# A change to a kernel

A Trainium2 kernel in Tile. Each change is traced through the code before it is run; then its result is given, and at the end why.

## The inputs

From the reference program:

~~~python
kernel_name = 'mk_conv_preact_d2_conv_nchw64_e1c7c7'
def setup_inputs(seed: int = 0):
    np.random.seed(seed)
    _w = jnp.asarray
    def _rec_inputs():
        import jax
        import jax.numpy as jnp
        _gk = jax.random.key(seed)
        x = -0.0006537 + 1.001 * jax.random.normal(jax.random.fold_in(_gk, 1), (4, 64, 96, 96), jnp.float32)
        return x
    x = _rec_inputs()
    def _L0_conv_setup():
        import jax, jax.numpy as jnp
        import numpy as np
        key = jax.random.key(seed)
        ks = jax.random.split(key, 10)
        B, C, H, W = (4, 64, 96, 96)
        C8 = C // 8
        R = C // 16
        s = 0.05
        return {'x': jax.random.normal(ks[0], (B, C, H, W), dtype=jnp.float32), 'wq': jax.random.normal(ks[1], (C8, C), dtype=jnp.float32) * s, 'bq': jnp.zeros((C8,), dtype=jnp.float32), 'wk': jax.random.normal(ks[2], (C8, C), dtype=jnp.float32) * s, 'bk': jnp.zeros((C8,), dtype=jnp.float32), 'wv': jax.random.normal(ks[3], (C, C), dtype=jnp.float32) * s, 'bv': jnp.zeros((C,), dtype=jnp.float32), 'ca_w1': jax.random.normal(ks[4], (R, C), dtype=jnp.float32) * s, 'ca_w2': jax.random.normal(ks[5], (C, R), dtype=jnp.float32) * s}
    _L0_conv_all = _L0_conv_setup()
    _L0_conv_in = {k: v for k, v in _L0_conv_all.items() if k in ('wq', 'bq', 'wk', 'bk', 'wv', 'bv', 'ca_w1', 'ca_w2', )}
    del _L0_conv_all
    def _L1_conv_setup():
        import jax, jax.numpy as jnp
        import numpy as np
        key = jax.random.key(seed)
        ks = jax.random.split(key, 5)
        B, C_in, C_out, H, W, k = (16, 64, 64, 256, 256, 16)
        scale = 1.0 / (C_in * C_out)
        return {'u': jax.random.normal(ks[0], (B, C_in, H, W), dtype=jnp.float32), 'W_pos_re': scale * jax.random.normal(ks[1], (C_in, C_out, k, k), dtype=jnp.float32), 'W_pos_im': scale * jax.random.normal(ks[2], (C_in, C_out, k, k), dtype=jnp.float32), 'W_neg_re': scale * jax.random.normal(ks[3], (C_in, C_out, k, k), dtype=jnp.float32), 'W_neg_im': scale * jax.random.normal(ks[4], (C_in, C_out, k, k), dtype=jnp.float32)}
    _L1_conv_all = _L1_conv_setup()
    _L1_conv_in = {k: v for k, v in _L1_conv_all.items() if k in ('W_pos_re', 'W_pos_im', 'W_neg_re', 'W_neg_im', )}
    del _L1_conv_all
    return {
        "x": x,
        "L0_conv_wq": _L0_conv_in["wq"],
        "L0_conv_bq": _L0_conv_in["bq"],
        "L0_conv_wk": _L0_conv_in["wk"],
        "L0_conv_bk": _L0_conv_in["bk"],
        "L0_conv_wv": _L0_conv_in["wv"],
        "L0_conv_bv": _L0_conv_in["bv"],
        "L0_conv_ca_w1": _L0_conv_in["ca_w1"],
        "L0_conv_ca_w2": _L0_conv_in["ca_w2"],
        "L1_conv_W_pos_re": _L1_conv_in["W_pos_re"],
        "L1_conv_W_pos_im": _L1_conv_in["W_pos_im"],
        "L1_conv_W_neg_re": _L1_conv_in["W_neg_re"],
        "L1_conv_W_neg_im": _L1_conv_in["W_neg_im"],
    }
~~~

## The kernel

This version passes the check below. Parts that the changes do not touch are left out, as marked.

~~~python
from contextlib import ExitStack
import concourse.bass as bass
import concourse.tile as tile
from concourse import mybir
from concourse._compat import with_exitstack
F32 = mybir.dt.float32
F32R = mybir.dt.float32r
AF = mybir.ActivationFunctionType
ALU = mybir.AluOpType
AX = mybir.AxisListType
PSUM = bass.MemoryType.PSUM
P = 128
B, C, H, W = 4, 64, 96, 96
N = H * W
NPAIR = B // 2
C8 = C // 8
R = C // 16
KW = 16
KH = 32
NB = 512
NBLK = N // NB
NCH = N // P
TILES = 2 * NCH
SIZE, HEAD = 7, 4
DIRECT = 12
AHEAD = 6 * SIZE
ALL = NPAIR * NBLK * TILES
ENGINES = {mybir.EngineType.PE, mybir.EngineType.Activation, mybir.EngineType.DVE}
LAG = 8
SIDE = 4
U = KH * KW * 4
UPAD = 4 * SIDE
STRIP = 8 * W
SQ = 32
NSQ = H // SQ
NSTRIP = N // STRIP
ADDED = (6, 8, 10)
GN_EPS = 1e-5
QK = 4 * C8
FIRST = {"wq": P, "wk": P, "wv": C + 2 * C8, "pav": P, "bq": 1, "bk": 1, "low": 2, "nhalf": 1,
         "bv": P, "bqk": 2 * C8}
SECOND = {"w1": 2 * R, "w2": P, "ident": P, "fw": 2 * KW, "fh": 4 * KH, "gh": 2 * H, "gw": 4 * W}
PLACE, _at = {}, 0
for _name, _n in {**FIRST, **SECOND}.items():
    PLACE[_name] = slice(_at, _at + _n)
    _at += _n
NCONST = _at
NFIRST = sum(FIRST.values())
NSLOT = 6
NLATE = 3 * NSQ * P
@with_exitstack
def tile_kernel(ctx: ExitStack, tc: tile.TileContext, x, cst, late, spec, out):
    nc = tc.nc
    xf = x.rearrange("b c h w -> (b c) (h w)")
    outf = out.rearrange("b c h w -> (b c) (h w)")
    const = ctx.enter_context(tc.tile_pool(name="const", bufs=1))
    xpool = ctx.enter_context(tc.tile_pool(name="xpool", bufs=1))
    small = ctx.enter_context(tc.tile_pool(name="small", bufs=2))
    dram = ctx.enter_context(tc.tile_pool(name="dram", bufs=1, space=bass.MemoryType.DRAM))
    cs = const.tile([P, NCONST], F32, tag="cs", name="cs")
    xs = []
    for p in range(NPAIR):
        xt = xpool.tile([P, N], F32, tag=f"x{p}", name=f"x{p}")
        for s in range(9):
            parts = 2 if p == 0 and s == 8 else 1
            for i in range(parts):
                cols = bass.ts(parts * s + i, N // 9 // parts)
                nc.sync.dma_start(xt[:, cols], xf[bass.ts(p, P), cols])
        if p == 0:
            nc.sync.dma_start(cs[:, :NFIRST], cst[:, :NFIRST])
        xs.append(xt)
    nc.sync.dma_start(cs[:, NFIRST:], cst[:, NFIRST:])
    vT = xpool.tile([P, NCH, P], F32, tag="vT", name="vT")
    def named(name, rows=P):
        return cs[:rows, PLACE[name]]
    pav, nhalf, low_sb, ident = named("pav"), named("nhalf"), named("low"), named("ident")
    turn = [0]
    def evacuate(dst, src):
        turn[0] ^= 1
        if turn[0]:
            nc.vector.tensor_copy(dst, src)
        else:
            nc.scalar.copy(dst, src)
    def group_stats(stats, bank, name):
        mv = small.tile([P, 2], F32, tag=f"mv_{name}", name=f"mv_{name}", bufs=1)
        mr = small.tile([P, 2], F32, tag=f"mr_{name}", name=f"mr_{name}")
        t = small.tile([P, 1], F32, tag="t", name=f"t_{name}")
        def first():
            nc.vector.bn_aggr(mv, stats.rearrange("p s k -> p (s k)"))
        def second():
            pm = bank(f"pm_{name}")
            nc.tensor.matmul(pm[:, 0:1], pav, mv[:, 0:1], start=True, stop=True)
            nc.vector.tensor_copy(mr[:, 0:1], pm[:, 0:1])
            d = small.tile([P, 1], F32, tag="d", name=f"d_{name}")
            nc.vector.tensor_tensor(d, mv[:, 0:1], mr[:, 0:1], ALU.subtract)
            nc.vector.scalar_tensor_tensor(t, d, d, mv[:, 1:2], ALU.mult, ALU.add)
        def third():
            pv = bank(f"pv_{name}")
            last = nc.tensor.matmul(pv[:, 0:1], pav, t, start=True, stop=True)
            ve = small.tile([P, 1], F32, tag="ve", name=f"ve_{name}")
            nc.vector.tensor_scalar(ve, pv[:, 0:1], GN_EPS, None, ALU.add)
            nc.gpsimd.tensor_tensor(mr[:, 1:2], ve, nhalf, ALU.pow)
            return last
        return mr, [first, second, third], mv
    def normalize(dst, src, mr):
        nc.vector.tensor_scalar(dst, src, mr[:, 0:1], mr[:, 1:2], ALU.subtract, ALU.mult)
    class Layer1:
        def __init__(self, p, gate, bank, move, queues):
            self.p, self.gate, self.bank, self.move, self.queues = p, gate, bank, move, queues
            self.vd = dram.tile([KH, 32, KW * C], F32, tag=f"vd{p}", name=f"vd_{p}")
            self.vt = None
        def combine(self, s, old):
            cols = bass.ts(s, STRIP)
            nc.vector.scalar_tensor_tensor(xs[self.p][:, cols], xs[self.p][:, cols], self.gate,
                                           old, ALU.mult, ALU.add)
        def spread(self, mr):
            p = self.p
            self.rs = small.tile([P, 3, 2], F32, tag="rs", name=f"rs_{p}")
            pr = self.bank(f"pr_{p}")
            for b in range(2):
                for part in range(2):
                    self.last = nc.tensor.matmul(pr[bass.ts(part, C), bass.ts(b, 2)],
                                                 ident[:, bass.ts(b, C)], mr,
                                                 start=True, stop=True)
            v = pr[:, :4].rearrange("q (b t) -> q t b", t=2)
            m = small.tile([P, 2], F32, tag="m", name=f"m_{p}")
# ... lines 127 to 130 left out
        def constant_mode(self):
            for part in range(2):
                rows = bass.ts(part, C)
                at = self.ut[rows, 2 * part:2 * part + 2]
                nc.vector.tensor_tensor(at, at, self.rs[rows, 2, :], ALU.add)
        def mix(self, q, half):
            pv = self.bank(f"pv_{self.p}_{q}_{half}")
            for k in range(2):
                kw = half * 2 + k
                for g in range(4):
                    at = ((4 * q + g) * KW + SIDE * kw) * 4
                    self.last = nc.tensor.matmul(
                        pv[bass.ts(g, 32), :].rearrange("q (n k o) -> q n k o", n=SIDE, o=C)[
                            :, :, k, :],
                        self.ut[:, at:at + 32],
                        self.wts[4 * q + g].rearrange("q (n k o) -> q n k o", n=SIDE, o=C)[
                            :, :, kw, :], start=True, stop=True)
            vm = self.vms[q].rearrange("q (n m) -> q n m", n=SIDE)
            self.move(vm[:, :, bass.ts(half, 2 * C)], pv.rearrange("q (n m) -> q n m", n=SIDE))
            if half == 0:
                return
            if q < KH // 4 - 1 and self.p == 1:
                self.queues[q % 2].dma_start(
                    self.vd[4 * q:4 * q + 4].rearrange("h s m -> (h s) m"), self.vms[q])
            else:
                for g in (0, 2, 3, 1):
                    stored = self.queues[min(g, 2)].dma_start(
                        self.vd[4 * q + g, :4 * SIDE], self.vms[q][32 * g:32 * g + 4 * SIDE, :])
            if self.p == 0 and q in (5, 7):
                self.back(q)
            elif q == 7:
                with tc.issue_after(stored.ins):
                    self.back(5)
                self.back(7)
        def back(self, q):
            if self.vt is None:
                self.vt = self.place_of_vt()
            row, M = 32 * KW * C, KW // SIDE * C
            first = KH // 2 * (q == 7)
            for b in range(2):
                for slot in range(2):
                    to = 64 * b + 32 * slot + first
                    of = self.vd[first, 2 * slot + b, :]
                    of = bass.AP(tensor=of.tensor, offset=of.offset,
                                 ap=[[row, 16], [4 * KW * C + M, SIDE], [1, M]])
                    self.queues[1 if q == 5 else 2 * slot].dma_start(
                        self.vt[to:to + 16, :].rearrange("h (n m) -> h n m", n=SIDE), of)
    class Hidden(Layer1):
        def __init__(self, p, gate, bank, move, work):
            super().__init__(p, gate, bank, move, (nc.sync,) * 3)
            self.work = work
            self.stats = small.tile([P, 2 * NSTRIP, 6], F32, tag="stats1", name=f"stats1_{p}")
            self.olds, self.xts, self.ah = {}, {}, None
            self.xd = dram.tile([NSTRIP, P, STRIP], F32, tag=f"xd{p}", name=f"xd_{p}")
            self.ad = dram.tile([H, 2 * KW, P], F32, tag=f"ad{p}", name=f"ad_{p}")
            self.zd = dram.tile([H, 2 * KW, 2, C], F32, tag=f"zd{p}", name=f"zd_{p}")
        def more_room(self):
            room = self.work.tile([P, 2 * KW * P], F32, tag="ah", name=f"room_{self.p}")
            rooms = [room[:, bass.ts(i, KW * C)] for i in range(4)]
            self.wts = (self.wts + rooms[:3]) * (KH // 8)
            self.place_of_vt = lambda: rooms[3]
        def fetch(self, s):
            p = self.p
            self.olds[s] = self.work.tile([P, STRIP], F32, tag="old", bufs=2, name=f"old_{p}_{s}")
            nc.sync.dma_start(self.olds[s], xf[bass.ts(p, P), bass.ts(s, STRIP)])
        def result(self, s, x1d):
            cols, old = bass.ts(s, STRIP), self.olds[s]
            if s + 1 < NSTRIP:
                self.fetch(s + 1)
            self.combine(s, old)
            nc.sync.dma_start(x1d[:, cols], xs[self.p][:, cols])
            nc.vector.transpose(old, xs[self.p][:, cols])
            nc.sync.dma_start(self.xd[s], old)
            for i in (2 * s, 2 * s + 1):
                nc.vector.bn_stats(self.stats[:, i, :], xs[self.p][:, bass.ts(i, STRIP // 2)])
        def turned(self, s):
            self.xts[s] = self.work.tile([W, STRIP // W * P], F32, tag="xT", bufs=2,
                                         name=f"xT_{self.p}_{s}")
            for n in range(NSQ):
                nc.sync.dma_start(
                    self.xts[s][bass.ts(n, SQ), :].rearrange("w (h k c) -> w h k c", k=4, c=SQ),
                    self.xd[s].rearrange("(k w) (h n c) -> n w h k c", k=4, n=NSQ, c=SQ)[n])
        def stats_steps(self):
            mr, steps, _ = group_stats(self.stats, self.bank, f"l1_{self.p}")
            return steps + [lambda: self.spread(mr)]
        def along_w(self, m):
            pa = self.bank(f"pa_{self.p}_{m}")
            for g in range(4):
                nc.tensor.matmul(pa[bass.ts(g, 2 * KW), :], named("fw", W),
                                 self.xts[2 * m + g // 2][:, bass.ts(g % 2, NB)],
                                 start=True, stop=True)
            ae = self.work.tile([P, NB], F32, tag="ae", bufs=2, name=f"ae_{self.p}_{m}")
            self.move(ae, pa)
            if self.ah is None:
                self.ah = self.work.tile([P, 2 * KW * P], F32, tag="ah", name=f"ah_{self.p}")
            for g in range(4):
                nc.sync.dma_start(
                    self.ad[16 * m + 4 * g:16 * m + 4 * g + 4].rearrange("i k c -> k i c"),
                    ae[bass.ts(g, 2 * KW), :].rearrange("k (i c) -> k i c", c=P))
            rows = bass.ts(m, 16)
            nc.sync.dma_start(self.ah[rows, :],
                                     self.ad[rows].rearrange("h k c -> h (k c)"))
        def along_h(self, b):
            ah = self.ah.rearrange("h (s k b c) -> h s k b c", k=KW, b=2, c=C)
            u = self.ut[:, :U].rearrange("q (h k n s b) -> q n k h s b", h=KH, n=SIDE, s=2, b=2)
            if b == 0:
                nc.vector.memset(self.ut[:, U:], 0.0)
            pu = self.bank(f"pu_{self.p}_{b}")
            fh = named("fh", H)
            for s in range(2):
                for part in range(2):
                    first = KH * (2 - s - part)
                    for k in range(2):
                        nc.tensor.matmul(pu[bass.ts(2 * part + k, SQ), :], fh[:, first:first + KH],
                                         ah[:H, s, :, b, bass.ts(k, SQ)],
                                         start=(s == 0), stop=(s == 1))
            t = self.work.tile([P, NB], F32, tag="ae", bufs=2, name=f"t_{self.p}_{b}")
            nc.vector.transpose(t, pu)
            t = t.rearrange("q (n k h) -> q n k h", n=SIDE, h=KH)
            lo, hi = slice(0, C), slice(C, P)
            nc.vector.tensor_scalar(u[:, :, :, :, 0, b], t, self.rs[:, 0, b:b + 1], None, ALU.mult)
# ... lines 252 to 255 left out
        def weights(self, rows):
            for h in rows:
                nc.sync.dma_start(self.wts[h], spec[h])
        def back_h(self, e, half):
            first = e * KW + half * (KW // 2)
            ks = slice(first, first + KW // 2)
            pz = self.banks(2)
            for b in range(2):
                rows = bass.ts(b, 2 * KH)
                nc.tensor.matmul(pz[:H, b, :], named("gh")[rows, bass.ts(e, H)],
                                 self.vt[rows, bass.ts(half, KW // 2 * C)], start=True, stop=True)
            for b in range(2):
                zt = self.work.tile([P, NB], F32, tag="ae", bufs=2, name=f"zt_{self.p}_{b}_{first}")
# ... lines 269 to 271 left out
            for j in range(4):
                nc.sync.dma_start(
                    self.z[32 * j + first:32 * j + first + KW // 2, :, :],
                    self.zd[j::4, ks, :, :].rearrange("h k b o -> k h (b o)"))
        def back_w(self, s, x1d):
            cols = bass.ts(s, STRIP)
            old = self.work.tile([P, STRIP], F32, tag="old", bufs=2, name=f"x1_{self.p}_{s}")
            nc.sync.dma_start(old, x1d[:, cols])
            py = self.banks(2)
            for i in range(2):
                for r in range(2):
                    rows, at = bass.ts(r, C), bass.ts(r, 2 * W)
                    for b in range(2):
                        nc.tensor.matmul(py[bass.ts(b, C), r, bass.ts(i, 2 * W)],
                                         self.z[rows, 2 * s + i, bass.ts(b, C)],
                                         named("gw")[rows, at], start=True, stop=True)
            o = old.rearrange("p (i r m) -> p i r m", i=2, r=2)
            nc.vector.tensor_tensor(
                o, py[:, :, :4 * W].rearrange("p r (i m) -> p i r m", i=2), o, ALU.add)
            nc.sync.dma_start(outf[bass.ts(self.p, P), cols], old)
    with tc.tile_pool(name="work", bufs=1) as work, \
            tc.tile_pool(name="kv", bufs=1) as kvp, \
            tc.tile_pool(name="q", bufs=2) as qp, \
            tc.tile_pool(name="att", bufs=1) as attp, \
            tc.tile_pool(name="ps_s", bufs=1, space=PSUM) as ps_s:
        banks = ps_s.tile([P, 8, NB], F32, tag="banks", name="banks")
        spare = [0]
        at = attp.tile([P, 14, NB], F32, tag="at", name="at")
        kT = kvp.tile([P, NBLK, 2, P], F32R, tag="kT", name="kT")
        split = [dram.tile([NBLK, QK, 3, NB], F32, tag=f"qk{p}", name=f"qk_{p}") for p in range(NPAIR)]
        stage = work.tile([P, 2 * KW * P], F32, tag="ah", name="stage").rearrange(
            "p (s m) -> p s m", m=NB // 2)
        def bank_a(name):
            return banks[:, spare[0], :]
        projected = [None]
        attended = [None]
        mark = [None]
        def low_or_high(dst, u, h, is_low):
            mark[0] = nc.vector.scalar_tensor_tensor(dst, h.bitcast(F32), is_low, u,
                                                     ALU.mult, ALU.add)
        def key_matmuls(p, s, side=0):
            pp = bank_a(f"pk_{p}_{s}")[:, bass.ts(side, NB // 2)]
            for e in range(2):
                cols = bass.ts(e, P // 2)
                projected[0] = nc.tensor.matmul(
                    pp[cols, :], named("wk")[:, cols],
                    xs[p][:, bass.ts(2 * s + e, NB // 2)], start=True, stop=True)
            return pp
        def key_splits(p, s, pp, ahead=False):
            shape = [P, NB // 2]
            u = qp.tile(shape, F32, tag="turned", name=f"full_k_{p}_{s}")
            h = qp.tile(shape, F32R, tag="t", name=f"high_k_{p}_{s}", bufs=1)
            if ahead:
                both(u, h, pp, named("bk"))
            else:
                nc.vector.tensor_scalar(u, pp, named("bk"), None, ALU.add)
                nc.vector.tensor_copy(h, u)
            low_or_high(kT[:, s, :, :], u.rearrange("p (m h) -> p h m", h=2),
                        h.rearrange("p (m h) -> p h m", h=2), low_sb[:, 1:2])
        def both(u, h, pp, bias):
            nc.scalar.activation(u, pp, AF.Identity, bias=bias)
            nc.vector.tensor_copy(h, u)
        def keys(p, s):
            key_splits(p, s, key_matmuls(p, s))
        def values_of(p, s, width=C + 2 * C8):
# ... lines 337 to 347 left out
            def values():
                for b in range(2):
                    nc.vector.tensor_tensor(
                        vT[:, 4 * s:4 * s + 4, bass.ts(b, C)].rearrange(
                            "p (h a) m -> p a h m", h=2),
                        pp[:, b, :, :C].rearrange("p (a h) m -> p a h m", h=2),
                        named("bv")[:, :C].unsqueeze(1).unsqueeze(1).to_broadcast([P, 2, 2, C]),
                        ALU.add)
            if width == C:
                return values
            u = qp.tile([P, 2, 4, 2 * C8], F32, tag="u", name=f"u_{p}_{s}")
# ... lines 359 to 364 left out
            def rest():
                t = qp.tile([P, 3, 2, 2, QK], F32R, tag="t", name=f"t_{p}_{s}", bufs=1)
# ... lines 367 to 376 left out
                turned = qp.tile([P, 3, 2, NB // 8], F32, tag="turned", name=f"turned_{p}_{s}")
# ... lines 378 to 385 left out
        def known_keys(p, s):
            come = stage[:, s % 16, :]
            for r in range(4):
                nc.gpsimd.dma_start(come[bass.ts(r, QK), :],
                                    split[p][s][:, r % 2, bass.ts(r // 2, NB // 2)])
            return lambda: nc.vector.tensor_copy(
                kT[:, s, :, :], come.rearrange("p (m h) -> p h m", h=2))
        def queries(p, n):
            q = qp.tile([P, NB], F32R, tag="q", name=f"q_{p}_{n}")
            for i in range(8):
                nc.sync.dma_start(
                    q[bass.ts(i, QK // 2), :].bitcast(F32),
                    split[p][n][bass.ts(i // 2 % 2, QK // 2), 2, :])
            return q
        def first_queries():
            pq = bank_a("pq_first")
            projected[0] = nc.tensor.matmul(pq, named("wq"), xs[0][:, :NB], start=True, stop=True)
            q = qp.tile([P, NB], F32R, tag="q", name="q_first")
            def splits():
                qu, qh = at[:, 12, :], at[:, 13, :].bitcast(F32R)
                both(qu, qh, pq, named("bq"))
                low_or_high(q, qu, qh, low_sb[:, 0:1])
            return q, splits
        def energies(t):
            for i in range(total[t] - sizes[t], total[t]):
                r = 32 * (i % 4)
                nc.tensor.matmul(banks[:, bank_of(i), :],
                                 kT[r:r + 32, i % TILES // 8, i // 4 % 2, :],
                                 ask[i // TILES][r:r + 32, :], start=True, stop=True)
        def bank_of(i):
            return order[burst[i]][i - total[burst[i]] + sizes[burst[i]]]
        def parts(t):
            head = heads[t]
            for lo, part in ((0, order[t][:head]), (head, order[t][head:])):
                if part:
                    yield 7 * (t % 2) + lo, min(part), len(part)
        def place(i):
            of, bank, _ = next(p for p in parts(burst[i]) if p[1] <= bank_of(i) < p[1] + p[2])
            return of + bank_of(i) - bank
        def sigmoids(t):
            for of, bank, n in parts(t):
                nc.scalar.activation(at[:, of:of + n, :], banks[:, bank:bank + n, :], AF.Sigmoid)
        def values_times(t):
            h = done[t - 1] if t else 0
            while h < done[t]:
                n = 1 if h % 2 or h + 1 == done[t] else 2
                yield h // 2, slice(h % 2 * NB // 2, (h % 2 + n) * NB // 2)
                h += n
# ... lines 434 to 448 left out
        def stats_of(p):
            stats = small.tile([P, NBLK, 6], F32, tag="stats", name=f"stats0_{p}")
            mr, steps, mv = group_stats(stats, bank_a, f"l0_{p}")
            each = [lambda s=s: nc.vector.bn_stats(stats[:, s, :], xs[p][:, bass.ts(s, NB)])
                    for s in range(NBLK)]
            norm = [lambda s=s: normalize(xs[p][:, bass.ts(s, NB)], xs[p][:, bass.ts(s, NB)], mr)
                    for s in range(NBLK)]
            return each + steps, norm, mv
        sums = [small.tile([P, NBLK], F32, tag=f"sums{p}", name=f"sums_{p}") for p in range(2)]
        maxs = [small.tile([P, NBLK], F32, tag=f"maxs{p}", name=f"maxs_{p}") for p in range(2)]
        def after(p):
            f = small.tile([P, 2], F32, tag="f", name=f"f_{p}")
            hid = small.tile([2 * R, 2], F32, tag="hid", name=f"hid_{p}")
            gate = small.tile([P, 1], F32, tag="gate", name=f"gate_{p}")
            def means():
                tot = small.tile([P, 1], F32, tag="tot", name=f"tot_{p}")
                nc.vector.tensor_reduce(tot, sums[p], AX.X, ALU.add)
                nc.vector.tensor_scalar(f[:, 0:1], tot, 1.0 / N, None, ALU.mult)
                nc.vector.tensor_reduce(f[:, 1:2], maxs[p], AX.X, ALU.max)
            def hidden():
                ph = bank_a(f"ph_{p}")
                nc.tensor.matmul(ph[:2 * R, 0:2], named("w1"), f, start=True, stop=True)
                nc.vector.tensor_scalar(hid, ph[:2 * R, 0:2], 0.0, None, ALU.max)
            def gates():
                pg = bank_a(f"pg_{p}")
                projected[0] = nc.tensor.matmul(pg[:, 0:2], named("w2", 2 * R), hid,
                                                start=True, stop=True)
                gsum = small.tile([P, 1], F32, tag="gsum", name=f"gsum_{p}")
                nc.vector.tensor_reduce(gsum, pg[:, 0:2], AX.X, ALU.add)
                nc.scalar.activation(gate, gsum, AF.Sigmoid)
            return gate, [means, hidden, gates], f
        def warm(s, n=NB // 2):
            nc.tensor.matmul(banks[:, 7, :n], xs[0][:, s * NB:s * NB + P], xs[0][:, s * NB:s * NB + n],
                             start=True, stop=True)
        table = small.tile([P, 1], F32, tag="t", name="table")
# ... lines 484 to 514 left out
        def end(t, step):
            ends.setdefault(t, []).append(step)
        def arrive(t, p, s):
            come = []
            end(t, lambda: come.append(known_keys(p, s)))
            end(t + (2 if p == 0 else 6), lambda: come[0]())
        chain, ready, started = [], [0], [0]
        def follow(own, step, wait=1, since=0):
            chain.append((own, step, wait, since))
        early = []
        def fetch():
            held = xpool.tile([P, N], F32, tag="x0", name="w_early")
            early.extend(held[:, bass.ts(i, KW * C)] for i in range(9))
            for i, w in enumerate(early):
                nc.gpsimd.dma_start(w, spec[NSLOT + i])
        def second_layer(first):
            gate, steps, _ = after(0)
            end(first, steps[0])
            for step in steps[1:]:
                follow(True, step, 2)
            l1 = Hidden(0, gate, bank_a, lambda dst, src: nc.vector.tensor_copy(dst, src), work)
            l1.banks = lambda n: banks[:, spare[0]:spare[0] + n, :]
            x1d = dram.tile([P, N], F32, tag="x1", name="x1d")
            end(first + 3, lambda: l1.fetch(0))
            for s in range(NSTRIP):
                end(first + 7 + 6 * s, lambda s=s: l1.result(s, x1d))
                end(first + 9 + 6 * s, lambda s=s: l1.turned(s))
            for m in range(H // 16):
                follow(True, lambda m=m: l1.along_w(m), 1, 22 + 12 * m)
            stats = l1.stats_steps()
            follow(None, stats[0])
            for step in stats[1:]:
                follow(True, step, 2)
            def workspace():
                ws = xpool.tile([P, N], F32, tag="x0", name="ws")
                l1.ut = ws[:, :U + UPAD]
                rows = [ws[:, U + UPAD + KW * C * i:U + UPAD + KW * C * (i + 1)]
                        for i in range(6)]
                l1.wts = rows[:5]
                l1.vms = [rows[5]] * (KH // 4)
                l1.z = ws[:, U + UPAD:U + UPAD + 3072].rearrange("q (h m) -> q h m", m=P)
                l1.weights(range(5))
            def more_room():
                l1.more_room()
                l1.weights(range(5, 8))
                l1.constant_mode()
            def mixing(q, half):
                l1.mix(q, half)
                if half and q + 2 < KH // 4:
                    l1.weights(range(4 * q + 8, 4 * q + 12))
            follow(None, workspace)
            for b in range(2):
                follow(True, lambda b=b: l1.along_h(b), 2)
            follow(None, more_room)
            for q in range(KH // 4):
                for half in range(2):
                    follow(True, lambda q=q, half=half: mixing(q, half), 2)
            for i in range(4):
                follow(2, lambda i=i: l1.back_h(i // 2, i % 2), 4 if i else 7)
            for s in range(NSTRIP):
                follow(2, lambda s=s: l1.back_w(s, x1d), 4 if s else 9)
            follow(None, fetch, 30)
# ... lines 577 to 583 left out
        def bank_order(few, odd, n):
            if way < 0:
                odd = not odd
            if few:
                a = [4, 5, 6, 3, 2, 1]
            elif n == HEAD:
                a = [4, 5, 6, 7, 3, 2, 1] if odd else [3, 4, 5, 6, 2, 1, 0]
            else:
                a = [5, 6, 7, 4, 3, 2, 1] if odd else [4, 5, 6, 3, 2, 1, 0]
                if way > 0 and n:
                    a[4:] = a[:3:-1]
            return a if way > 0 else [7 - bank for bank in a]
# ... lines 596 to 666 left out
        T = len(sizes)
# ... lines 668 to 672 left out
        with tc.manual_schedule(engines=ENGINES):
# ... lines 674 to 678 left out
            for t in range(T):
# ... lines 680 to 689 left out
                at_work = next((i for i in range(old, len(items)) if sum(
                    c.stop - c.start for _, c in items[:i]) >= heads[min(t + 1, T - 1)] * NB // 2), len(items))
                attend(items[old:at_work])
                i, put_by = 0, []
                for size, step in together.get(t, ()):
                    spare[0] = min(order[t + 1][i:i + size])
                    i += size
                    put_by += [step() or (lambda: None)]
                attend(items[at_work:])
                for step in put_by:
# ... lines 700 to 707 left out
        with tc.issue_after(attended[0].ins):
            for n in (NB, NB // 2):
                nc.tensor.matmul(banks[:, 3, :n], cs[:, :P], cs[:, :n], start=True, stop=True)
        for step in steps:
            step()
    with tc.tile_pool(name="tail", bufs=1, reuse_waits="tile") as tail, \
            ExitStack() as banks:
        def psum(name, bufs=1):
            return banks.enter_context(
                tc.tile_pool(name=name, bufs=bufs, space=PSUM, reuse_waits="tile"))
        def place_of(tag, name):
            return tail.tile([P, KW * C], F32, tag=tag, name=name)
        def weight(tag, h):
            wts[h] = place_of(tag, f"w_{h}")
            nc.gpsimd.dma_start(wts[h], spec[h])
        wts = {NSLOT + i: w for i, w in enumerate(early)}
        for h in range(NSLOT - 4):
            weight(f"w{h}", h)
        lc = tail.tile([P, NLATE], F32, tag="late", name="lc")
        nc.gpsimd.dma_start(lc, late)
        fw = lc[:, :NSQ * P]
        fh = lc[:, NSQ * P:3 * NSQ * P].rearrange("q (s m) -> q s m", s=2)
        w_mid = tail.tile([P, 4 * KW * C], F32, tag="z", name="w_mid")
        for i in range(4):
            wts[NSLOT - 4 + i] = w_mid[:, bass.ts(i, KW * C)]
            nc.gpsimd.dma_start(wts[NSLOT - 4 + i], spec[NSLOT - 4 + i])
        def occupy(n, behind, pool):
            pd = pool.tile([P, NB], F32, tag="idle", bufs=1, name=f"idle_{behind.ins.name}")
            with tc.issue_after(behind.ins):
                for _ in range(n):
                    nc.tensor.matmul(pd, cs[:, :P], cs[:, :NB], start=True, stop=True)
        small_bank = psum("ps_m")
        l1 = Layer1(1, gate, lambda name: small_bank.tile([P, NB], F32, tag="m", name=name),
                    evacuate, (nc.sync, nc.gpsimd, nc.scalar))
        l1.wts = wts
        occupy(4, projected[0], small_bank)
        x1 = xs[1]
        mr, steps, mv = group_stats(None, l1.bank, "l1_1")
        nc.vector.scalar_tensor_tensor(mv[:, 0:1], f[:, 0:1], gate, mv1[:, 0:1], ALU.mult, ALU.add)
        less = small.tile([P, 1], F32, tag="less", name="less")
        nc.vector.tensor_scalar(less, mv[:, 0:1], -1.0, None, ALU.mult)
        squares = small.tile([P, NSTRIP], F32, tag="squares", name="squares")
        pa_bank, pu_bank = psum("ps_w"), psum("ps_u")
        pu = [pu_bank.tile([P, NB], F32, tag=f"u{b}", name=f"pu_{b}") for b in range(2)]
        along_h = []
        for s in ADDED:
            cols = bass.ts(s, STRIP)
            nc.scalar.activation(x1[:, cols], x1[:, cols], AF.Copy, scale=gate)
            nc.gpsimd.dma_start(x1[:, cols], again[:, cols], accum_op=ALU.add)
        for s in range(NSTRIP):
            cols = bass.ts(s, STRIP)
            if s not in ADDED:
                l1.combine(s, again[:, cols])
            xt = place_of(f"t{s % 4}", f"xt_{s}")[:, :STRIP]
            nc.vector.transpose(xt, x1[:, cols])
            nc.scalar.activation(again[:, cols], x1[:, cols], AF.Square, bias=less,
                                 accum_out=squares[:, s:s + 1])
            n, i = divmod(s, NSTRIP // NSQ)
            if i == 0:
                pa = pa_bank.tile([P, 2 * NB], F32, tag="a", name=f"pa_{n}", bufs=2)
            v = xt.rearrange("q (h n c) -> q n h c", n=NSQ, c=SQ)
            for k in range(NSQ):
                last = nc.tensor.matmul(pa[:, bass.ts(i, STRIP // NSQ)], fw[:, bass.ts(k, P)],
                                        v[:, k], start=(k == 0), stop=(k == NSQ - 1))
# ... lines 772 to 782 left out
            if n == 0:
                along_h[0](0)
                along_h[0](1)
        with tc.issue_after(last.ins):
            along_h[1](1)
        var = small.tile([P, 1], F32, tag="var", name="var")
        nc.vector.tensor_reduce(var, squares, AX.X, ALU.add)
        nc.vector.tensor_scalar(mv[:, 1:2], var, 1.0 / N, None, ALU.mult)
        steps[1]()
# ... lines 792 to 794 left out
        for i in range(9):
            h = NSLOT + 9 + i
            wts[h] = again[:, bass.ts(i, KW * C)]
            nc.gpsimd.dma_start(wts[h], spec[h])
        late_rows = iter(range(NSLOT + 18, KH))
        for tag in ("t2", "t3", "t1", "a0", "a1", "a2"):
            weight(tag, next(late_rows))
        l1.spread(mr)
        occupy(4, l1.last, small_bank)
        l1.ut = tail.tile([P, U + UPAD], F32, tag="u", name="u_1")
        nc.vector.memset(l1.ut[:, U:], 0.0)
        u = l1.ut[:, :U].rearrange("q (h k n s b) -> q n k h s b", n=SIDE, s=2, b=2, h=KH)
        lo, hi = slice(0, C), slice(C, P)
        t = place_of("s", "t")
        for b in range(2):
            tb = t[:, bass.ts(b, NB)]
            nc.vector.transpose(tb, pu[b].rearrange("q (c k) -> q k c", k=KW))
            tb = tb.rearrange("q (n k h) -> q n k h", n=SIDE, h=KH)
            nc.scalar.activation(u[:, :, :, :, 0, b], tb, AF.Copy, scale=l1.rs[:, 0, b:b + 1])
            nc.vector.tensor_scalar(u[lo, :, :, :, 1, b], tb[hi], l1.rs[hi, 1, b:b + 1], None,
                                    ALU.mult)
            nc.vector.tensor_scalar(u[hi, :, :, :, 1, b], tb[lo], l1.rs[lo, 0, b:b + 1], None,
                                    ALU.mult)
        l1.constant_mode()
        for tag in ("t0", "s"):
            weight(tag, next(late_rows))
        l1.vms = [tail.tile([P, KW * C], F32, tag="vm", bufs=4, name=f"vm_{q}")
                  for q in range(KH // 4)]
        banks.close()
        mix_bank = psum("ps_v", 1)
        l1.bank = lambda name: mix_bank.tile([P, NB], F32, tag="v", name=name, bufs=7)
        l1.place_of_vt = lambda: place_of("w0", "vt")
        gh = tail.tile([P, 2 * P], F32, tag="gh", name="gh_in_fours")
        nc.vector.memset(gh, 0.0)
        for e in range(2):
            nc.vector.tensor_copy(
                gh[:, bass.ts(e, P)].rearrange("q (j i) -> q j i", j=4)[:, :, :H // 4],
                named("gh")[:, bass.ts(e, H)].rearrange("q (i j) -> q j i", j=4))
        for q in range(KH // 4):
            l1.mix(q, 0)
            l1.mix(q, 1)
        occupy(9, l1.last, mix_bank)
        banks.close()
        pz_bank, NO = psum("ps_z"), C // 4
        pz = [[pz_bank.tile([P, NB], F32, tag=f"z{b}{i}", name=f"pz_{b}_{i}") for i in range(4)]
              for b in range(2)]
        for i in range(4):
            for e in range(2):
                for b in range(2):
                    last = nc.tensor.matmul(
                        pz[b][i][:, bass.ts(e, KW * NO)], gh[bass.ts(b, 2 * KH), bass.ts(e, P)],
                        l1.vt[bass.ts(b, 2 * KH), :].rearrange("q (k o) -> q k o", o=C)[
                            :, :, bass.ts(i, NO)], start=True, stop=True)
        z = tail.tile([P, P, SQ], F32, tag="z", name="z_1")
        for i in range(4):
            for b in range(2):
                nc.vector.transpose(z[:, b * C + i * NO:b * C + (i + 1) * NO, :],
                                    pz[b][i].rearrange("q (k o) -> q o k", o=NO))
        banks.close()
        py_bank = psum("ps_y", 3)
        occupy(2, last, py_bank)
        for s in range(NSTRIP):
            py = py_bank.tile([P, 2, NB], F32, tag="y", name=f"py_{s}")
            for i in range(2):
                for r in range(2):
                    rows = bass.ts(r, C)
                    nc.tensor.matmul(py[:, r, bass.ts(i, 2 * W)], z[rows, :, 2 * s + i],
                                     named("gw")[rows, bass.ts(r, 2 * W)], start=True, stop=True)
            cols = bass.ts(s, STRIP)
            o = x1[:, cols].rearrange("q (i r m) -> q i r m", i=2, r=2)
            nc.vector.tensor_tensor(
                o, py[:, :, :4 * W].rearrange("q r (i m) -> q i r m", i=2), o, ALU.add)
            (nc.sync, nc.scalar)[s % 2].dma_start(outf[bass.ts(1, P), cols], x1[:, cols])
def _constants(l0):
    import numpy as np
    kh = np.r_[0:KH // 2, H - KH // 2:H]
    kw = np.arange(KW)
    tw = 2 * np.pi * ((np.arange(W)[:, None] * kw) % W) / W
    th = 2 * np.pi * ((np.arange(H)[:, None] * kh) % H) / H
    cw, sw, ch, sh = np.cos(tw), np.sin(tw), np.cos(th), np.sin(th)
    ortho = 1.0 / np.sqrt(H * W)
    twice = np.where(kw == 0, 1.0, 2.0)[:, None] * ortho
    row = np.arange(P)
    a = np.zeros((P, NCONST), np.float32)
    def put(name, what, rows=slice(0, P)):
        a[rows, PLACE[name]] = what
# ... lines 881 to 885 left out
    for b in range(2):
        rows = slice(b * C, (b + 1) * C)
        at = PLACE["wv"].start
        for i, w in enumerate(("wv", "wq", "wk")):
            n = len(l0[w])
            a[rows, at:at + n] = l0[w].T
            at += n
        for i, w in enumerate(("bq", "bk")):
            at = PLACE["bqk"].start + i * C8
            a[:, at:at + C8] = l0[w][None, :]
        a[rows, PLACE["w1"].start + b * R:PLACE["w1"].start + (b + 1) * R] = l0["ca_w1"].T
        a[b * R:(b + 1) * R, PLACE["w2"].start + b * C:PLACE["w2"].start + (b + 1) * C] = \
            l0["ca_w2"].T
    put("bv", np.tile(l0["bv"], 2)[None, :])
    put("pav", np.kron(np.eye(P // 2), np.full((2, 2), 0.5)))
    put("low", -np.stack([row % 2, row // 16 % 2], 1))
    put("nhalf", -0.5)
    put("ident", np.eye(P))
    put("fw", np.concatenate([cw, -sw], 1) * ortho, slice(0, W))
    put("fh", np.concatenate([-ch, sh, ch, -sh], 1), slice(0, H))
    gh = [np.concatenate([ch.T, -sh.T], 0), np.concatenate([sh.T, ch.T], 0)]
    put("gh", np.tile(np.concatenate(gh, 1), (2, 1)))
    put("gw", np.kron(np.eye(4), np.concatenate([twice * cw.T, -twice * sw.T], 0)))
    fw = np.concatenate([cw, -sw], 1) * ortho
    b = [np.kron(np.eye(4), fw[n * SQ:(n + 1) * SQ]) for n in range(NSQ)]
    for c, s in ((ch, sh), (sh, -ch)):
        for n in range(NSQ):
            rows = slice(n * SQ, (n + 1) * SQ)
            m = np.concatenate([np.kron(np.eye(2), c[rows]), np.kron(np.eye(2), s[rows])], 1)
            b.append(np.tile(m, (2, 1)))
    return a, np.concatenate(b, 1).astype(np.float32)
def kernel(**inputs):
    import numpy as np
    import concourse.bacc as bacc
    from concourse.bass_utils import run_bass_kernel_spmd
    given = {k: np.asarray(a) for k, a in inputs.items()}
    l0 = {k[len("L0_conv_"):]: a for k, a in given.items() if k.startswith("L0_conv_")}
    rows = [np.stack([given[f"L1_conv_W_{s}_re"], given[f"L1_conv_W_{s}_im"]])
            .transpose(3, 0, 1, 4, 2) for s in ("pos", "neg")]
    cst, late = _constants(l0)
    sent = {
        "x": given["x"],
        "cst": cst,
        "late": late,
        "spec": np.concatenate(rows).reshape(KH, P, KW * C),
    }
    nc = bacc.Bacc("TRN2", target_bir_lowering=False, num_devices=1)
    arrays, args = {}, []
    for name, a in sent.items():
        arrays[f"in_{name}_dram"] = np.ascontiguousarray(a)
        args.append(nc.dram_tensor(f"in_{name}_dram", a.shape, mybir.dt.from_np(a.dtype),
                                   kind="ExternalInput").ap())
    args.append(nc.dram_tensor("out_0_dram", (B, C, H, W), F32, kind="ExternalOutput").ap())
    with tile.TileContext(nc) as tc:
        tile_kernel(tc, *args)
    r = run_bass_kernel_spmd(nc, [arrays], core_ids=[0])
    return r.results[0]["out_0_dram"]
~~~

## The check

Each version is built for the chip and then run in the instruction-level simulator with its race detector on. The run must end, and the outputs must be finite and agree with the reference within bounds. A version can fail by a data race, a semaphore race, a deadlock, NaN or inf, wrong values, a read of memory that it has not written, or a refusal by the build. The simulator fills memory that was never written with NaN and refuses most reads of bytes that still belong to an earlier tile. Tile gives a tile its slot at its first write; tiles of one tag take their slots in the order in which the code first writes them, while other ready work may be reordered; a deadlock over slots is found when the kernel is built.

## Change 1, to the kernel above

~~~diff
--- before.py
+++ after.py
@@ -48,6 +48,8 @@
 NFIRST = sum(FIRST.values())
 NSLOT = 6
 NLATE = 3 * NSQ * P
+NPICK = 2
+PICK = P + 4 * (NPICK - 1)
 @with_exitstack
 def tile_kernel(ctx: ExitStack, tc: tile.TileContext, x, cst, late, spec, out):
     nc = tc.nc
@@ -149,32 +151,46 @@
             self.move(vm[:, :, bass.ts(half, 2 * C)], pv.rearrange("q (n m) -> q n m", n=SIDE))
             if half == 0:
                 return
-            if q < KH // 4 - 1 and self.p == 1:
-                self.queues[q % 2].dma_start(
-                    self.vd[4 * q:4 * q + 4].rearrange("h s m -> (h s) m"), self.vms[q])
-            else:
-                for g in (0, 2, 3, 1):
-                    stored = self.queues[min(g, 2)].dma_start(
+            if self.p == 0 or q < KH // 4 - NPICK:
+                for g in range(4):
+                    queue = self.queues[2 if q == KH // 4 - NPICK - 1 and g > 1 else 0]
+                    stored = queue.dma_start(
                         self.vd[4 * q + g, :4 * SIDE], self.vms[q][32 * g:32 * g + 4 * SIDE, :])
             if self.p == 0 and q in (5, 7):
-                self.back(q)
-            elif q == 7:
+                self.back(KH // 2 * (q == 7), KH // 2, self.queues[0])
+            if self.p == 1 and q == 4:
+                self.vt = self.place_of_vt()
+                nc.vector.memset(self.vt, 0.0)
+                self.back(0, KH // 2, self.queues[1])
+            if self.p == 1 and q == KH // 4 - NPICK - 1:
                 with tc.issue_after(stored.ins):
-                    self.back(5)
-                self.back(7)
-        def back(self, q):
+                    self.back(KH // 2, KH // 2 - 4 * NPICK, self.queues[0])
+        def pick(self, picks):
+            last = KH // 4 - 1
+            pd = [self.bank(f"picked_{n}") for n in range(SIDE)]
+            for q in range(last - NPICK + 1, last + 1):
+                for n in range(SIDE):
+                    at = n * PICK + 4 * (last - q)
+                    self.last = nc.tensor.matmul(
+                        pd[n][:, :KW // SIDE * C], picks[:, at:at + P],
+                        self.vms[q][:, bass.ts(n, KW // SIDE * C)],
+                        start=(q == last - NPICK + 1), stop=(q == last))
+            for n in range(SIDE):
+                cols = bass.ts(n, KW // SIDE * C)
+                nc.vector.tensor_tensor(self.vt[:, cols], pd[n][:, :KW // SIDE * C],
+                                        self.vt[:, cols], ALU.add)
+        def back(self, first, rows, queue):
             if self.vt is None:
                 self.vt = self.place_of_vt()
             row, M = 32 * KW * C, KW // SIDE * C
-            first = KH // 2 * (q == 7)
             for b in range(2):
                 for slot in range(2):
                     to = 64 * b + 32 * slot + first
                     of = self.vd[first, 2 * slot + b, :]
                     of = bass.AP(tensor=of.tensor, offset=of.offset,
-                                 ap=[[row, 16], [4 * KW * C + M, SIDE], [1, M]])
-                    self.queues[1 if q == 5 else 2 * slot].dma_start(
-                        self.vt[to:to + 16, :].rearrange("h (n m) -> h n m", n=SIDE), of)
+                                 ap=[[row, rows], [4 * KW * C + M, SIDE], [1, M]])
+                    queue.dma_start(
+                        self.vt[to:to + rows, :].rearrange("h (n m) -> h n m", n=SIDE), of)
     class Hidden(Layer1):
         def __init__(self, p, gate, bank, move, work):
             super().__init__(p, gate, bank, move, (nc.sync,) * 3)
@@ -185,7 +201,7 @@
             self.ad = dram.tile([H, 2 * KW, P], F32, tag=f"ad{p}", name=f"ad_{p}")
             self.zd = dram.tile([H, 2 * KW, 2, C], F32, tag=f"zd{p}", name=f"zd_{p}")
         def more_room(self):
-            room = self.work.tile([P, 2 * KW * P], F32, tag="ah", name=f"room_{self.p}")
+            room = xpool.tile([P, 2 * KW * P], F32, tag="ah", name=f"room_{self.p}")
             rooms = [room[:, bass.ts(i, KW * C)] for i in range(4)]
             self.wts = (self.wts + rooms[:3]) * (KH // 8)
             self.place_of_vt = lambda: rooms[3]
@@ -222,7 +238,7 @@
             ae = self.work.tile([P, NB], F32, tag="ae", bufs=2, name=f"ae_{self.p}_{m}")
             self.move(ae, pa)
             if self.ah is None:
-                self.ah = self.work.tile([P, 2 * KW * P], F32, tag="ah", name=f"ah_{self.p}")
+                self.ah = xpool.tile([P, 2 * KW * P], F32, tag="ah", name=f"ah_{self.p}")
             for g in range(4):
                 nc.sync.dma_start(
                     self.ad[16 * m + 4 * g:16 * m + 4 * g + 4].rearrange("i k c -> k i c"),
@@ -299,7 +315,7 @@
         at = attp.tile([P, 14, NB], F32, tag="at", name="at")
         kT = kvp.tile([P, NBLK, 2, P], F32R, tag="kT", name="kT")
         split = [dram.tile([NBLK, QK, 3, NB], F32, tag=f"qk{p}", name=f"qk_{p}") for p in range(NPAIR)]
-        stage = work.tile([P, 2 * KW * P], F32, tag="ah", name="stage").rearrange(
+        stage = xpool.tile([P, 2 * KW * P], F32, tag="ah", name="stage").rearrange(
             "p (s m) -> p s m", m=NB // 2)
         def bank_a(name):
             return banks[:, spare[0], :]
@@ -525,8 +541,10 @@
         def fetch():
             held = xpool.tile([P, N], F32, tag="x0", name="w_early")
             early.extend(held[:, bass.ts(i, KW * C)] for i in range(9))
+            early.extend(xpool.tile([P, 4 * KW * C], F32, tag="ah", name="w_mid")[
+                :, bass.ts(i, KW * C)] for i in range(4))
             for i, w in enumerate(early):
-                nc.gpsimd.dma_start(w, spec[NSLOT + i])
+                nc.gpsimd.dma_start(w, spec[NSLOT + i - (13 if i > 8 else 0)])
         def second_layer(first):
             gate, steps, _ = after(0)
             end(first, steps[0])
@@ -720,17 +738,15 @@
         def weight(tag, h):
             wts[h] = place_of(tag, f"w_{h}")
             nc.gpsimd.dma_start(wts[h], spec[h])
-        wts = {NSLOT + i: w for i, w in enumerate(early)}
+        wts = {NSLOT + i - (13 if i > 8 else 0): w for i, w in enumerate(early)}
+        lc = tail.tile([P, NLATE], F32, tag="late", name="lc")
+        nc.gpsimd.dma_start(lc, late[:, :NLATE])
+        fw = lc[:, :NSQ * P]
+        fh = lc[:, NSQ * P:3 * NSQ * P].rearrange("q (s m) -> q s m", s=2)
         for h in range(NSLOT - 4):
             weight(f"w{h}", h)
-        lc = tail.tile([P, NLATE], F32, tag="late", name="lc")
-        nc.gpsimd.dma_start(lc, late)
-        fw = lc[:, :NSQ * P]
-        fh = lc[:, NSQ * P:3 * NSQ * P].rearrange("q (s m) -> q s m", s=2)
-        w_mid = tail.tile([P, 4 * KW * C], F32, tag="z", name="w_mid")
-        for i in range(4):
-            wts[NSLOT - 4 + i] = w_mid[:, bass.ts(i, KW * C)]
-            nc.gpsimd.dma_start(wts[NSLOT - 4 + i], spec[NSLOT - 4 + i])
+        picks = tail.tile([P, SIDE * PICK], F32, tag="pick", name="picks")
+        nc.gpsimd.dma_start(picks, late[:, NLATE:])
         def occupy(n, behind, pool):
             pd = pool.tile([P, NB], F32, tag="idle", bufs=1, name=f"idle_{behind.ins.name}")
             with tc.issue_after(behind.ins):
@@ -819,7 +835,7 @@
         for tag in ("t0", "s"):
             weight(tag, next(late_rows))
         l1.vms = [tail.tile([P, KW * C], F32, tag="vm", bufs=4, name=f"vm_{q}")
-                  for q in range(KH // 4)]
+                  for q in range(4)] + early[:4]
         banks.close()
         mix_bank = psum("ps_v", 1)
         l1.bank = lambda name: mix_bank.tile([P, NB], F32, tag="v", name=name, bufs=7)
@@ -833,7 +849,8 @@
         for q in range(KH // 4):
             l1.mix(q, 0)
             l1.mix(q, 1)
-        occupy(9, l1.last, mix_bank)
+        l1.pick(picks)
+        occupy(1, l1.last, mix_bank)
         banks.close()
         pz_bank, NO = psum("ps_z"), C // 4
         pz = [[pz_bank.tile([P, NB], F32, tag=f"z{b}{i}", name=f"pz_{b}_{i}") for i in range(4)]
@@ -845,7 +862,7 @@
                         pz[b][i][:, bass.ts(e, KW * NO)], gh[bass.ts(b, 2 * KH), bass.ts(e, P)],
                         l1.vt[bass.ts(b, 2 * KH), :].rearrange("q (k o) -> q k o", o=C)[
                             :, :, bass.ts(i, NO)], start=True, stop=True)
-        z = tail.tile([P, P, SQ], F32, tag="z", name="z_1")
+        z = xpool.tile([P, P, SQ], F32, tag="ah", name="z_1")
         for i in range(4):
             for b in range(2):
                 nc.vector.transpose(z[:, b * C + i * NO:b * C + (i + 1) * NO, :],
@@ -913,6 +930,13 @@
             rows = slice(n * SQ, (n + 1) * SQ)
             m = np.concatenate([np.kron(np.eye(2), c[rows]), np.kron(np.eye(2), s[rows])], 1)
             b.append(np.tile(m, (2, 1)))
+    for n in range(SIDE):
+        pick = np.zeros((P, PICK))
+        for g in range(4):
+            for slot in range(2):
+                for i in range(2):
+                    pick[32 * g + 4 * n + 2 * slot + i, 64 * i + 32 * slot + KH - 4 + g] = 1.0
+        b.append(pick)
     return a, np.concatenate(b, 1).astype(np.float32)
 def kernel(**inputs):
     import numpy as np
~~~

### Trace

1. Hunks in order.
- Constants: `NPICK = 2`, `PICK = 128 + 4 = 132`.
- `mix`: stores of `vms` to `vd` for p=0 (all q) and p=1 (q<6); `back` called at new points; memset of `vt`.
- New `pick`: four PSUM tiles of tag `v`, reads `picks` and `vms[6..7]`, adds into `vt`.
- `back(first, rows, queue)`: row count and queue become arguments.
- `more_room`, `along_w`, `stage`: tag `ah` moves from `work` to `xpool` (bufs=1).
- `fetch`: `early` gains four views of tag `ah`, loaded from `spec[2..5]`.
- Tail: `wts` map, `late[:, :NLATE]`, old `w_mid` (tag `z`) removed, `picks` tile added.
- `l1.vms`: four `vm` tiles plus `early[:4]`.
- `l1.pick(picks)`, `occupy(1, ...)`.
- `z_1` moves to `xpool`, tag `ah`.
- `_constants`: four pick matrices appended to `late`.

2. Stores and `back`. Does `back` read a `vd` row that was never stored? The store writes `vd[4q+g, :16]`. The pattern `[[row, rows], [4*KW*C + M, SIDE], [1, M]]` from row `2*slot+b` reaches rows `4n+2*slot+b`, at most 15.
- p=1, q=4: `back(0, 16)` reads h 0..15, stored at q=0..3.
- p=1, q=5: `back(16, 8)` reads h 16..23, stored at q=4, 5.
- p=0: q=5 gives first=0, q=7 gives first=16 with h 16..31, and all q are stored.
`vd` is a pool tile, so Tile tracks each load against its stores. Every byte read has a writer.

3. `vt` for p=1. `if half == 0: return` lets the q=4 block run once. Tag `w0` is held by `wts[0]`, last read in `mix(0, 1)`, so the slot is free. `nc.vector.memset(self.vt, 0.0)` writes all 128 partitions ahead of the DMAs. Rows 24..31 of each group of 32 hold 0 until `pick`.

4. `pick` indices. The constant has a 1 at row `32g+4n+2*slot+i`, column `64i+32*slot+28+g`.
- q=7: `at = 132n`, output row `64b+32*slot+28+g`, which is h=28+g.
- q=6: `at = 132n+4` shifts the window, giving h=24+g.
- Largest end: 396+4+128 = 528 = `SIDE*PICK`, inside the tile; `late` has 1152+528 columns.
Columns `bass.ts(n, 256)` match the `M` offset of `back`. Rows 16..31 of each `vms` group meet zero weights; `self.move` writes them from matmuls over `ut[:, at:at+32]`, padded by the memset of `ut[:, U:]`, so they are finite. Each `pd[n]` is its own bank, with `start` at q=6 and `stop` at q=7. The add takes one PSUM input. PSUM use is 7 (`v`) + 1 (`idle`) = 8 banks. The arithmetic agrees with the old path.

5. `vms[4..7] = early[0..3]`, which are `wts[6..9]`. These are read in `mix` at q=1 and q=2 and overwritten from q=4 on, within the tile `w_early`, where the write-after-read is tracked. `wts[10..14]` lie in other columns and stay intact.

6. SBUF during the tail, bytes per partition: `x0`, `x1`, `vT` 110592; `ah` 16384; `cs` 1613×4 padded 6464; ten 4096-byte tags 40960; `late` 4608; `u` 8256; `vm` 16384; `gh` 1024; `pick` 2112; `small` about 4096. The sum is 210880. The Trainium skill, SBUF — State Buffer, gives about 208 KiB usable. The printed tiles fit by about 1,900 bytes; the definition of `again` is in lines left out.

7. `fetch`. The index map `NSLOT + i - 13` for i=9..12 gives 2, 3, 4, 5, the same in the DMA and in `wts`. How many tiles does the new line make?
`early.extend(xpool.tile([P, 4 * KW * C], F32, tag="ah", name="w_mid")[:, bass.ts(i, KW * C)] for i in range(4))`
The `xpool.tile(...)` call is the element expression of the generator, so it is evaluated on each trip. The line above it binds `held` once; this one does not. The result is four separate tiles A, B, C, D of tag `ah`, with `wts[2]` in A, `wts[3]` in B, `wts[4]` in C and `wts[5]` in D. `xpool` has `bufs=1` and the call gives no `bufs`, so they share one slot.

8. Order on that slot: `stage`, `ah_0`, `room_0`, A, B, C, D, `z_1`. A gets the slot after `back_h` has finished with `rooms[3]`. B gets it at `nc.gpsimd.dma_start(w, spec[3])` only once A is released, which needs every reader of A.

9. Readers of A in the tail. `mix(0, 0)` runs `for k ... for g ...` into one bank `pv`:
- k=0: g=0 `wts[0]`, g=1 `wts[1]`, g=2 A, g=3 B.
- k=1: g=0, g=1, g=2 A again, g=3 B.
- `mix(0, 1)` reads A at kw=2, 3, again alternating with B.
The matmul (k=0, g=3) waits for B's DMA. That DMA waits for A's release. The release waits for the matmul (k=1, g=2), which the code places after (k=0, g=3) in the same PSUM tile.

10. Can reordering break this cycle? It would need all four readers of A issued before the first reader of B. Tile keeps two TensorE instructions on one bank of a tile in queue order, and both matmuls write the single-bank `pv`. The Trainium skill, PSUM — Partial Sum Buffer, states that matmuls start and complete in program order, so neither of these two matmuls overtakes the other once the queue is fixed. (k=1, g=2) therefore stays behind (k=0, g=3), and A and B have to be live together in one slot. The same alternation holds for C and D in `mix(1, 0)` at g=0 and g=1. The wait cannot be met.

11. Remaining places. `z_1` follows D on the tag and would take the slot after `mix(1, 1)`; its 128×32×4 = 16384 bytes equal the slot. The removed `w_mid` of tag `z` took away only the wait of `z_1` on those weights, which the tag `ah` now supplies. `tc.issue_after(stored.ins)` at q=5 refers to g=3, issued on `queues[2]` (scalar), while `back` issues on `queues[0]` (sync); this affects ordering hints only, and the data edges of step 2 remain. The lines that drive `chain` and define `again` are left out.

12. Weighing. Steps 2 to 5 find the new data path consistent, and step 6 finds the printed tiles fitting narrowly. Steps 7 to 10 find four tiles sharing one `ah` slot while their readers alternate inside one PSUM bank. That cycle does not depend on timing and is a slot deadlock, found when the kernel is built, before any race or value check. A space refusal from unseen allocations is possible but ranks below it. The forecast is a deadlock reported at build.

Verdict before the run: it deadlocks (chance of passing: 6 in 100).

### Result

The version deadlocked.

~~~text
DeadlockException: Deadlock detected!
Tile w_mid_12687 (needed by I-12700, InstDMACopy from kernel.py::547) is waiting for a slot of tag 'ah' of pool 'xpool' (bufs=1); all of that tag's slots are held by w_mid_12686.
Tile vt_15610 (needed by I-15611, InstMemset from kernel.py::163) is waiting for a slot of tag 'w0' of pool 'tail' (bufs=1); all of that tag's slots are held by w_0_15270.
If the tiles on a line above must be live at the same time, raise bufs= for their tag or give some of them another tag.
  line 963, in kernel: with tile.TileContext(nc) as tc:
~~~

## Trying a fix

Steps 7 to 10 found it: `w_mid_12687` waits at the DMA of line 547 for the one `ah` slot, held by `w_mid_12686`. `vt_15610` waiting for `w_0_15270` follows from it. The repair must supply one tile, bound before the generator, with four views.

~~~diff
--- before.py
+++ after.py
@@ -542,6 +542,6 @@
             held = xpool.tile([P, N], F32, tag="x0", name="w_early")
             early.extend(held[:, bass.ts(i, KW * C)] for i in range(9))
-            early.extend(xpool.tile([P, 4 * KW * C], F32, tag="ah", name="w_mid")[
-                :, bass.ts(i, KW * C)] for i in range(4))
+            mid = xpool.tile([P, 4 * KW * C], F32, tag="ah", name="w_mid")
+            early.extend(mid[:, bass.ts(i, KW * C)] for i in range(4))
             for i, w in enumerate(early):
                 nc.gpsimd.dma_start(w, spec[NSLOT + i - (13 if i > 8 else 0)])
~~~

The four weight rows fill one tile of 16384 bytes, so no load waits for another row's readers. `mix(0, 0)` can then run, `w_0` is released and `vt` gets its slot; `z_1` follows the one `w_mid`. Space does not grow: the trace's 210880 bytes of about 208 KiB stay, with `again` likely on `vT`. The main risks are a space refusal and a fault in left-out lines; the pick indices and store order agree on paper. Chance of passing: 88 in 100.

The patched version passed the check.

The pass confirms that the one-tile `w_mid` cures the deadlock and that `vt` then gets its slot. It also shows that the patched version fits its memory, though the forecast's "likely on `vT`" was a guess at left-out lines and stays unproven. Nothing of the change is given up and no ordering is added. The try's "must" was too strict: as the message says, more slots or other tags for the four tiles would also break the cycle, where the space allows it. No other printed allocation shows the slip. The patched version was not run on a chip, and no hunk was tested alone.

## Why change 1 failed

The message gives the rule: tiles that must be live at the same time need separate slots, through `bufs` or another tag. One tile that holds all of their data serves as well. Before the change `w_mid = tail.tile([P, 4 * KW * C], F32, tag="z", name="w_mid")` was bound once ahead of its loop, and `bass.ts(i, KW * C)` cut the four rows from it. One tile held all four weights, so no row waited for the readers of another. The patch restores that form on tag `ah`.

On a chip. The build stops while the instructions are being ordered, so no program exists and nothing reaches a chip.

The trace in hindsight. Step 7 decided it by counting four tiles from the generator; steps 9 and 10 closed the cycle. In step 3, "so the slot is free" did not hold in the failing version, where later reads of `wts[0]` sat behind the blocked matmul; it holds once those reads can run. Step 6 rested on a guess for `small` and on the left-out definition of `again`; step 11 noted left-out lines. The patched version differs only in the `w_mid` allocation, with the same slot size, so its pass settles the space doubt and, in the simulator, the `back`, `pick` and `vms` paths of steps 2 to 5.

To carry over. When a change moves an allocation into a generator, a comprehension or a loop, count how often `pool.tile(...)` is evaluated and compare that with the tag's `bufs`. More tiles than slots is sound where each tile's last use can come before the next tile's first write. If the readers of those tiles alternate in an order that the scheduler has to keep, as the matmuls into one bank do here, the tiles must be live together.
